# A change to a kernel

A Trainium2 kernel in Tile. Each change is traced through the code before it is run; then its result is given, and at the end why.

## The inputs

The reference program's inputs, by name, type and shape:

~~~text
x: float32 [64, 128, 512]
fside_16xSxS_0: float32 [16, 128, 128]
cond_64: float32 [64, 64]
mask_BxS_bk0: bool [64, 128]
mask_BxS_bf1: bool [64, 128]
L0_cond_g_in: float32 [512]
L0_cond_null_attn_bias: float32 [16]
L0_cond_Wq: float32 [512, 1024]
L0_cond_Wkv: float32 [512, 128]
L0_cond_Wo: float32 [1024, 512]
L0_cond_g_out: float32 [512]
L1_cond_g_norm: float32 [512]
L1_cond_Wq: float32 [512, 1024]
L1_cond_Wkv: float32 [512, 128]
L1_cond_q_scale: float32 [64]
L1_cond_k_scale: float32 [64]
L1_cond_null_attn_bias: float32 [16]
L1_cond_w0: float32 [1, 512]
L1_cond_b0: float32 [512]
L1_cond_g0: float32 [512]
L1_cond_w1: float32 [512, 512]
L1_cond_b1: float32 [512]
L1_cond_g1: float32 [512]
L1_cond_w2: float32 [512, 16]
L1_cond_b2: float32 [16]
L1_cond_Wout: float32 [1024, 512]
L1_cond_g_out: float32 [512]
~~~

## The kernel

This version passes the check below.

~~~python
from contextlib import ExitStack
import concourse.bass as bass
import concourse.tile as tile
from concourse import mybir
from concourse.masks import make_identity
from concourse._compat import with_exitstack
F32 = mybir.dt.float32
F32R = mybir.dt.float32r
I32 = mybir.dt.int32
U8 = mybir.dt.uint8
AF = mybir.ActivationFunctionType
ALU = mybir.AluOpType
AX = mybir.AxisListType
PSUM = bass.MemoryType.PSUM
P = 128
S = 128
DIM = 512
H = 16
DH = 64
NC = DIM // P
NP = H // 2
NQ = H * DH
VC, LC, KC, QC = 0, DH, DH + H, 2 * DH + H
WC = QC + NQ
BANKS = ((0, QC + 4 * DH), (QC + 4 * DH, 6 * DH), (QC + 10 * DH, 6 * DH))
MB = 2
EPS = 1e-5
NEG = -1e38
NORM2_MIN = 1e-24
ENGINES = {
    mybir.EngineType.PE,
    mybir.EngineType.DVE,
    mybir.EngineType.Activation,
    mybir.EngineType.Pool,
}
@with_exitstack
def tile_two_attention_layers(ctx: ExitStack, tc: tile.TileContext, a, out: bass.AP):
    nc = tc.nc
    x = a["x"]
    B = x.shape[0]
    def pool(name, bufs, **kw):
        return ctx.enter_context(tc.tile_pool(name=name, bufs=bufs, **kw))
    const = pool("const", 1)
    def cons(shape, name, dt=F32):
        return const.tile(shape, dt, tag=name, name=name)
    wts = pool("wts", 1)
    stg = pool("stg", 2)
    p1 = pool("p1", 1)
    p2 = pool("p2", 2)
    p4 = pool("p4", 4)
    ps_sim = pool("ps_sim", 2, space=PSUM)
    ps_tr = pool("ps_tr", 2, space=PSUM)
    ps_q = pool("ps_q", 3, space=PSUM)
    ps_y = pool("ps_y", 1, space=PSUM)
    pdr = pool("dram", 1, space=bass.MemoryType.DRAM)
    mid = pdr.tile([B, S, DIM], F32, tag="mid", name="mid")
    bias1 = pdr.tile([P, H, S], F32, tag="bias1", name="bias1")
    ident = cons([P, P], "ident")
    make_identity(nc, ident)
    neghalf = cons([P, 6], "neghalf")
    nc.gpsimd.memset(neghalf, -0.5)
    NB = 2
    kbh = [cons([P, 2, S], f"kbh{i}", F32R) for i in range(NB)]
    kbl = [cons([P, 2, S], f"kbl{i}", F32R) for i in range(NB)]
    a3s = [cons([P, 3, 32], f"a3{i}") for i in range(NB)]
    for i in range(NB):
        nc.gpsimd.memset(kbh[i].bitcast(F32), 0.0)
        nc.gpsimd.memset(kbl[i].bitcast(F32), 0.0)
        nc.gpsimd.memset(a3s[i], 0.0)
    names = (
        ("L0_cond_g_in", "L0_cond_Wq", "L0_cond_Wkv", "L0_cond_Wo", "L0_cond_g_out",
         "L0_cond_null_attn_bias"),
        ("L1_cond_g_norm", "L1_cond_Wq", "L1_cond_Wkv", "L1_cond_Wout", "L1_cond_g_out",
         "L1_cond_null_attn_bias"),
    )
    masks = (a["mask_BxS_bk0"], a["mask_BxS_bf1"])
    def pow_neghalf(t, n):
        nc.gpsimd.tensor_tensor(t, t, neghalf[:, 0:n], ALU.pow)
    def ln_stats(src):
        st = p4.tile([P, 6], F32, tag="st", name="st")
        nc.vector.bn_stats(st, src)
        mv = p4.tile([P, 2], F32, tag="mv", name="mv")
        nc.vector.bn_aggr(mv, st)
        rs = p4.tile([P, 1], F32, tag="rs", name="rs")
        nc.gpsimd.tensor_scalar_add(rs, mv[:, 1:2], EPS)
        pow_neghalf(rs, 1)
        return mv[:, 0:1], rs
    def split_lo(lo, src, hi):
        nc.vector.tensor_tensor(lo, src, hi.bitcast(F32), ALU.subtract)
    nk = cons([P, DH], "nk")
    nc.scalar.dma_start(out=nk, in_=a["cond_64"][0].partition_broadcast(P))
    nvcol = cons([P, 1], "nvcol")
    for t in range(2):
        nc.scalar.dma_start(out=nvcol[t * DH : (t + 1) * DH, :], in_=a["cond_64"][1][:, None])
    ks2 = cons([P, DH], "ks2")
    ksc = cons([P, DH], "ksc")
    nc.scalar.dma_start(out=ksc, in_=a["L1_cond_k_scale"].partition_broadcast(P))
    nc.scalar.dma_start(out=ks2, in_=a["L1_cond_q_scale"].partition_broadcast(P))
    nc.vector.scalar_tensor_tensor(ks2, ks2, 8.0, ksc, ALU.mult, ALU.mult)
    nk1 = cons([P, DH], "nk1")
    nn = cons([P, 1], "nn")
    nc.vector.tensor_tensor(nk1, nk, nk, ALU.mult)
    nc.vector.tensor_reduce(nn, nk1, AX.X, ALU.add)
    nc.gpsimd.tensor_scalar_max(nn, nn, NORM2_MIN)
    pow_neghalf(nn, 1)
    nc.vector.scalar_tensor_tensor(nk1, nk, nn, ks2, ALU.mult, ALU.mult)
    def prep_layer(L, w):
        g_in, Wq, Wkv, Wo, g_out, nb = (a[n] for n in names[L])
        key = nk if L == 0 else nk1
        raws = {}
        def first():
            w["gin"] = p1.tile([P, NC], F32, tag="gin", name="gin")
            with nc.allow_non_contiguous_dma(reason="512 gains, once"):
                nc.scalar.dma_start(out=w["gin"], in_=g_in.rearrange("(c p) -> p c", p=P))
            w["nbias"] = p2.tile([P, H], F32, tag="nbias", name="nbias")
            nc.scalar.dma_start(out=w["nbias"], in_=nb.partition_broadcast(P))
            w["wh"] = wts.tile([P, NC, WC], F32R, tag=f"wh{L}", name="wh")
            w["wl"] = wts.tile([P, NC, WC], F32R, tag=f"wl{L}", name="wl")
        def load(c):
            cs = slice(c * P, (c + 1) * P)
            raw = raws[c] = stg.tile([P, WC], F32, tag="stage", name="raw")
            nc.sync.dma_start(out=raw[:, QC:WC], in_=Wq[cs, :])
            nc.sync.dma_start(out=raw[:, KC:QC], in_=Wkv[cs, 0:DH])
            nc.sync.dma_start(out=raw[:, VC : VC + DH], in_=Wkv[cs, DH : 2 * DH])
        def gain(c):
            raw = raws[c]
            gc = w["gin"][:, c : c + 1]
            nc.vector.tensor_scalar(
                raw[:, QC:WC], raw[:, QC:WC], gc, DH**-0.5 if L == 0 else 1.0,
                ALU.mult, ALU.mult,
            )
            nc.vector.tensor_scalar_mul(raw[:, KC:QC], raw[:, KC:QC], gc)
            nc.vector.tensor_scalar_mul(raw[:, VC : VC + DH], raw[:, VC : VC + DH], gc)
        def null(c):
            raw = raws[c]
            for k in range(2):
                prod = p2.tile([P, NP, DH], F32, tag="h", name="prod")
                nc.gpsimd.tensor_tensor(
                    prod,
                    raw[:, QC + k * DIM : QC + (k + 1) * DIM].rearrange(
                        "p (h d) -> p h d", h=NP
                    ),
                    key[:, None, :].to_broadcast([P, NP, DH]),
                    ALU.mult,
                )
                nc.vector.tensor_reduce(
                    raw[:, LC + NP * k : LC + NP * (k + 1)], prod, AX.X, ALU.add
                )
        def high(c):
            nc.scalar.copy(w["wh"][:, c, :], raws[c])
        def low(c):
            split_lo(w["wl"][:, c, :], raws[c], w["wh"][:, c, :])
        steps = [(first,), (load, 0), (load, 1)]
        for c in range(NC):
            steps += [(gain, c), (null, c), (high, c), (low, c)]
            if c + 2 < NC:
                steps.append((load, c + 2))
        return steps
    def prep_out(L, w):
        Wo = a[names[L][3]].rearrange("(c p) m -> p c m", p=P)
        raws = {}
        tags = ("woh", "wol") if L == 0 else ("wh0", "wl0")
        def first():
            w["gout"] = p1.tile([P, DIM], F32, tag="gout", name="gout")
            nc.scalar.dma_start(out=w["gout"], in_=a[names[L][4]].partition_broadcast(P))
            w["woh"] = wts.tile([P, NP, DIM], F32R, tag=tags[0], name="woh")
            w["wol"] = wts.tile([P, NP, DIM], F32R, tag=tags[1], name="wol")
            nvst = w["nvst"] = p2.tile([P, NP * 98], F32, tag="pT", name="nvst")
            nc.gpsimd.memset(nvst, 0.0)
            for t in range(2):
                half = slice(t * DH, (t + 1) * DH)
                nc.vector.tensor_copy(
                    nvst[half, :].rearrange("p (a b) -> p a b", b=98)[:, :, t : t + 65 : 32],
                    nvcol[half, :, None].to_broadcast([DH, NP, 3]),
                )
            w["pn"] = ps_y.tile([96, DIM], F32, tag="y", name="pn")
        def load(m):
            raws[m] = stg.tile([P, 2, DIM], F32, tag="stage", name="rawo")
            nc.sync.dma_start(out=raws[m], in_=Wo[:, 2 * m : 2 * m + 2, :])
        def split(m):
            ms = slice(2 * m, 2 * m + 2)
            nc.scalar.copy(w["woh"][:, ms, :], raws[m])
            split_lo(w["wol"][:, ms, :], raws[m], w["woh"][:, ms, :])
        def null(m):
            for k in range(2):
                hp = 2 * m + k
                nc.tensor.matmul(
                    w["pn"], w["nvst"][:, hp * 96 : (hp + 1) * 96], raws[m][:, k, :],
                    start=(hp == 0), stop=(hp == NP - 1),
                )
        def last():
            w["nw"] = p1.tile([96, DIM], F32R, tag="nw", name="nw")
            nc.scalar.copy(w["nw"], w["pn"])
            split_lo(w["nw"][64:96, :], w["pn"][64:96, :], w["nw"][64:96, :])
        steps = [(first,), (load, 0), (load, 1)]
        for m in range(4):
            steps += [(split, m), (null, m)]
            if m + 2 < 4:
                steps.append((load, m + 2))
        return steps + [(last,)]
    def causal(bias, m):
        nc.gpsimd.affine_select(
            out=bias, in_=bias, compare_op=ALU.is_ge, fill=NEG, base=0,
            pattern=[[0, m], [-1, S]], channel_multiplier=1,
        )
    def prep_bias0(w):
        w["bias"] = wts.tile([P, H, S], F32, tag="bias", name="bias0")
        for m in range(4):
            ms = slice(4 * m, 4 * m + 4)
            nc.scalar.dma_start(
                out=w["bias"][:, ms, :],
                in_=a["fside_16xSxS_0"].rearrange("h i j -> i h j")[:, ms, :],
            )
            causal(w["bias"][:, ms, :], 4)
    def prep_bias1():
        d = {}
        def rows():
            big = wts.tile([P, 5, DIM], F32, tag="wh1", name="rows")
            for n, name in enumerate(("w0", "b0", "g0", "b1", "g1")):
                src = a[f"L1_cond_{name}"]
                if len(src.shape) == 2:
                    src = src[0]
                d[name] = big[:, n, :]
                nc.scalar.dma_start(out=d[name], in_=src.partition_broadcast(P))
            d["w1"] = wts.tile([P, NC, DIM], F32, tag="wl1", name="w1")
            nc.sync.dma_start(
                out=d["w1"], in_=a["L1_cond_w1"].rearrange("(c p) m -> p c m", p=P)
            )
            d["w2"] = cons([P, NC, H], "w2")
            nc.scalar.dma_start(
                out=d["w2"], in_=a["L1_cond_w2"].rearrange("(c p) m -> p c m", p=P)
            )
            d["b2"] = cons([H, 1], "b2")
            nc.scalar.dma_start(out=d["b2"], in_=a["L1_cond_b2"][:, None])
            for n in range(2):
                d["hT", n] = stg.tile([P, NC, 2 * P], F32, tag="stage", name="hT")
        def first(t):
            posi = p4.tile([P, 1], I32, tag="posi", name="posi")
            nc.gpsimd.iota(posi, [[0, 1]], base=S - 1 - t * P, channel_multiplier=-1)
            pos = p4.tile([P, 1], F32, tag="pos", name="pos")
            nc.vector.tensor_copy(pos, posi)
            d["h", t] = p2.tile([P, DIM], F32, tag="h", name="h0")
            nc.vector.scalar_tensor_tensor(
                d["h", t], d["w0"], pos, d["b0"], ALU.mult, ALU.add
            )
            d["stats", t] = ln_stats(d["h", t])
        def second(t):
            ps = d["ps"] = ps_q.tile([P, DIM], F32, tag="q", name="ps_h1")
            for c in range(NC):
                nc.tensor.matmul(
                    ps, d["hT", 0][:, c, t * P : (t + 1) * P], d["w1"][:, c, :],
                    start=(c == 0), stop=(c == NC - 1),
                )
            d["h", t] = p2.tile([P, DIM], F32, tag="h", name="h1")
            nc.vector.tensor_tensor(d["h", t], ps, d["b1"], ALU.add)
            d["stats", t] = ln_stats(d["h", t])
        def silu(n, t):
            mean, rs = d["stats", t]
            h = d["h", t]
            nc.vector.scalar_tensor_tensor(
                h, h, mean, d[f"g{n}"], ALU.subtract, ALU.mult
            )
            nc.vector.tensor_scalar_mul(h, h, rs)
            sg = p2.tile([P, DIM], F32, tag="yn", name="sg")
            nc.scalar.activation(sg, h, AF.Sigmoid)
            nc.vector.tensor_tensor(h, h, sg, ALU.mult)
        def turn(n, t):
            ps = ps_tr.tile([P, NC, P], F32, tag="tr", name="ps_hT")
            for c in range(NC):
                nc.tensor.transpose(ps[:, c, :], d["h", t][:, c * P : (c + 1) * P], ident)
            nc.vector.tensor_copy(d["hT", n][:, :, t * P : (t + 1) * P], ps)
        def table():
            pst = ps_q.tile([H, 2 * P], F32, tag="q", name="ps_table")
            for c in range(NC):
                nc.tensor.matmul(
                    pst, d["w2"][:, c, :], d["hT", 1][:, c, :],
                    start=(c == 0), stop=(c == NC - 1),
                )
            tb = p2.tile([H, 2 * P], F32, tag="h", name="table")
            nc.vector.tensor_scalar_add(tb, pst, d["b2"])
            scratch = pdr.tile([H, 2 * P], F32, tag="scratch", name="scratch")
            nc.sync.dma_start(out=scratch, in_=tb)
            d["flipped"] = wts.tile([P, H, S], F32, tag="wh1", name="flipped")
            nc.sync.dma_start(
                out=d["flipped"],
                in_=bass.AP(scratch.tensor, scratch.offset, [[1, P], [2 * P, H], [1, S]]),
            )
            rev = d["rev"] = p2.tile([P, P], F32, tag="h", name="rev")
            nc.gpsimd.memset(rev, 0.0)
            nc.gpsimd.affine_select(
                out=rev, in_=rev, compare_op=ALU.not_equal, fill=1.0, base=-(P - 1),
                pattern=[[1, P]], channel_multiplier=1,
            )
            d["bias"] = wts.tile([P, H, S], F32, tag="wl1", name="bias1")
        def reverse(m):
            ms = slice(4 * m, 4 * m + 4)
            ps = ps_tr.tile([P, 4, S], F32, tag="tr", name="ps_rev")
            nc.tensor.matmul(ps, d["rev"], d["flipped"][:, ms, :], start=True, stop=True)
            nc.vector.tensor_copy(d["bias"][:, ms, :], ps)
            causal(d["bias"][:, ms, :], 4)
            nc.sync.dma_start(out=bias1[:, ms, :], in_=d["bias"][:, ms, :])
        steps = [(rows,)]
        for n, f in enumerate((first, second)):
            for t in range(2):
                steps += [(f, t), (silu, n, t), (turn, n, t)]
        return steps + [(table,)] + [(reverse, m) for m in range(4)]
    madds = {}
    def mask_row(L, b):
        g = b // MB
        if (L, g) not in madds:
            mu8 = p2.tile([P, MB, S], U8, tag="mu8", name="mu8")
            nc.sync.dma_start(
                out=mu8.rearrange("p b s -> p (b s)"),
                in_=masks[L].rearrange("b s -> (b s)")[MB * g * S : MB * (g + 1) * S]
                .partition_broadcast(P),
            )
            madd = p2.tile([P, MB, S], F32, tag="madd", name="madd")
            nc.gpsimd.tensor_scalar(madd, mu8, -NEG, NEG, ALU.mult, ALU.add)
            madds[L, g] = madd
        return madds[L, g][:, b % MB, :]
    class Batch:
        def __init__(self, L, b, t):
            self.L, self.b, self.t = L, b, t
            self.src = (x if L == 0 else mid)[b]
        def load(self):
            self.x = p2.tile([P, DIM], F32, tag="x", name="x")
            nc.sync.dma_start(out=self.x, in_=self.src)
        def reload(self):
            self.xr = p2.tile([P, DIM], F32, tag="xr", name="xr")
            nc.sync.dma_start(out=self.xr, in_=self.src)
        def stats(self):
            self.mean, self.rs = ln_stats(self.x)
        def norm(self):
            nc.vector.tensor_scalar(
                self.x, self.x, self.mean, self.rs, ALU.subtract, ALU.mult
            )
        def norm_T(self):
            pt = ps_tr.tile([P, NC, P], F32, tag="tr", name="pt_x")
            for c in range(NC):
                nc.tensor.transpose(pt[:, c, :], self.x[:, c * P : (c + 1) * P], ident)
            self.xh = p1.tile([P, NC, P], F32R, tag="xh", name="xh")
            self.xl = p1.tile([P, NC, P], F32R, tag="xl", name="xl")
            nc.scalar.copy(self.xh, pt)
            split_lo(self.xl, pt, self.xh)
        def project(self, w):
            self.w = w
            self.q = p1.tile([P, NQ], F32, tag="q", name="q")
            self.pss, self.rn = [], []
            self.nln = p2.tile([P, H], F32, tag="nln", name="nln")
            steps = []
            def mm(n, k, lhs, rhs, c):
                n0, nn = BANKS[n]
                if k == 0:
                    self.pss.append(ps_q.tile([P, nn], F32, tag="q", name="pq"))
                nc.tensor.matmul(
                    self.pss[n], lhs[:, c, :], rhs[:, c, n0 : n0 + nn],
                    start=(k == 0), stop=(k == 3 * NC - 1),
                )
                if k == 3 * NC - 1:
                    self.take(n)
            for n in range(3):
                k = 0
                for c in range(NC):
                    for lhs, rhs in (
                        (self.xh, w["wh"]), (self.xh, w["wl"]), (self.xl, w["wh"])
                    ):
                        steps.append((mm, n, k, lhs, rhs, c))
                        k += 1
            return steps
        def heads(self, n):
            n0, nn = BANKS[n]
            h0, h1 = max(n0 - QC, 0) // DH, (n0 + nn - QC) // DH
            return h0, h1, nn - (h1 - h0) * DH
        def take(self, n):
            ps = self.pss[n]
            nn = BANKS[n][1]
            h0, h1, e = self.heads(n)
            if n == 0:
                self.v = p2.tile([P, DH], F32, tag="v", name="v")
                nc.scalar.copy(self.v, ps[:, VC : VC + DH])
                self.kd = p1.tile([P, 2, DH], F32, tag="kd", name="kd")
            if self.L == 0:
                nc.scalar.copy(self.q[:, h0 * DH : h1 * DH], ps[:, e:nn])
                if n == 0:
                    nc.vector.tensor_copy(
                        self.kd, ps[:, None, KC:QC].to_broadcast([P, 2, DH])
                    )
                    nc.vector.scalar_tensor_tensor(
                        self.nln, ps[:, LC:KC], -1.0, self.w["nbias"],
                        ALU.mult, ALU.subtract,
                    )
                return
            if n == 0:
                e = KC
            m = (nn - e) // DH
            sq = p2.tile([P, 6 * DH], F32, tag="sq", name="sq")
            nc.scalar.activation(sq[:, 0 : m * DH], ps[:, e:nn], AF.Square)
            rn = p4.tile([P, 6], F32, tag="rn", name="rn")
            self.rn.append(rn)
            nc.vector.tensor_reduce(
                rn[:, 0:m], sq[:, 0 : m * DH].rearrange("p (h d) -> p h d", d=DH),
                AX.X, ALU.add,
            )
            nc.gpsimd.tensor_scalar_max(rn[:, 0:m], rn[:, 0:m], NORM2_MIN)
            pow_neghalf(rn[:, 0:m], m)
        def scale(self, n):
            if self.L == 0:
                return
            ps, rn = self.pss[n], self.rn[n]
            h0, h1, e = self.heads(n)
            g = 1 if n == 0 else 0
            nh = h1 - h0
            if n == 0:
                nc.vector.scalar_tensor_tensor(
                    self.kd, ps[:, None, KC:QC].to_broadcast([P, 2, DH]), rn[:, 0:1],
                    ks2[:, None, :].to_broadcast([P, 2, DH]), ALU.mult, ALU.mult,
                )
                nc.vector.tensor_scalar_mul(self.nln, ps[:, LC:KC], -1.0)
            nc.vector.tensor_tensor(
                self.q[:, h0 * DH : h1 * DH].rearrange("p (h d) -> p h d", d=DH),
                ps[:, e : e + nh * DH].rearrange("p (h d) -> p h d", d=DH),
                rn[:, g : g + nh, None].to_broadcast([P, nh, DH]),
                ALU.mult,
            )
            nln = self.nln[:, h0:h1]
            nc.vector.tensor_tensor(nln, nln, rn[:, g : g + nh], ALU.mult)
            nc.vector.tensor_tensor(nln, nln, self.w["nbias"][:, h0:h1], ALU.subtract)
        def key_T(self):
            self.kh, self.kl = kbh[self.t % NB], kbl[self.t % NB]
            pk = ps_tr.tile([P, P], F32, tag="tr", name="pt_k")
            nc.tensor.transpose(pk, self.kd.rearrange("p t d -> p (t d)"), ident)
            for t in range(2):
                half = slice(t * DH, (t + 1) * DH)
                nc.scalar.copy(self.kh[half, t, :], pk[half, :])
            for t in range(2):
                half = slice(t * DH, (t + 1) * DH)
                split_lo(self.kl[half, t, :], pk[half, :], self.kh[half, t, :])
        def query_T(self, m):
            if m == 0:
                self.qh = p1.tile([P, NP, P], F32R, tag="qh", name="qh")
                self.ql = p1.tile([P, NP, P], F32R, tag="ql", name="ql")
            pt = ps_tr.tile([P, 4, P], F32, tag="tr", name="pt_q")
            for k in range(4):
                hp = 4 * m + k
                nc.tensor.transpose(pt[:, k, :], self.q[:, hp * P : (hp + 1) * P], ident)
            ms = slice(4 * m, 4 * m + 4)
            nc.scalar.copy(self.qh[:, ms, :], pt)
            split_lo(self.ql[:, ms, :], pt, self.qh[:, ms, :])
        def bias_mask(self, m):
            if m == 0:
                self.mrow = mask_row(self.L, self.b)
                self.bm = [None] * 4
            self.bm[m] = p1.tile([P, 4, S], F32, tag=f"bm{m}", name="bm")
            nc.gpsimd.tensor_tensor(
                self.bm[m], self.w["bias"][:, 4 * m : 4 * m + 4, :],
                self.mrow[:, None, :].to_broadcast([P, 4, S]), ALU.add,
            )
        def logits(self, m):
            if m == 0:
                self.s = [None] * 4
                self.mx = p2.tile([P, H], F32, tag="mx", name="mx")
                self.den = p2.tile([P, H], F32, tag="den", name="den")
                self.a3 = a3s[self.t % NB]
            ms = slice(4 * m, 4 * m + 4)
            mx = self.mx
            s = self.s[m] = p1.tile([P, 4, S + 1], F32, tag=f"s{m}", name="s")
            sim = ps_sim.tile([P, 4, S], F32, tag="sim", name="sim")
            for k in range(2):
                hp = 2 * m + k
                o = sim[:, 2 * k : 2 * k + 2, :]
                nc.tensor.matmul(o, self.qh[:, hp, :], self.kh, start=True, stop=False)
                nc.tensor.matmul(o, self.qh[:, hp, :], self.kl, start=False, stop=False)
                nc.tensor.matmul(o, self.ql[:, hp, :], self.kh, start=False, stop=True)
            nc.vector.tensor_scalar_mul(s[:, :, S], self.nln[:, ms], -1.0)
            for k in range(4):
                h = 4 * m + k
                nc.vector.tensor_tensor_reduce(
                    s[:, k, 0:S], sim[:, k, :], self.bm[m][:, k, :], 1.0, NEG,
                    ALU.add, ALU.max, mx[:, h : h + 1],
                )
            nc.vector.scalar_tensor_tensor(
                mx[:, ms], mx[:, ms], -1.0, self.nln[:, ms], ALU.mult, ALU.min
            )
        def exps(self, m):
            s = self.s[m]
            for k in range(4):
                h = 4 * m + k
                nc.scalar.activation(
                    s[:, k, :], s[:, k, :], AF.Exp, bias=self.mx[:, h : h + 1],
                    accum_out=self.den[:, h : h + 1],
                )
        def weigh(self, m):
            ms = slice(4 * m, 4 * m + 4)
            s, den = self.s[m], self.den
            nc.vector.reciprocal(den[:, ms], den[:, ms])
            nc.gpsimd.tensor_tensor(
                s, s, den[:, ms, None].to_broadcast([P, 4, S + 1]), ALU.mult
            )
            nc.gpsimd.tensor_copy(
                self.a3[:, :, ms], s[:, None, :, S].to_broadcast([P, 3, 4])
            )
        def weights_T(self, m):
            if m % 2 == 0:
                self.pT = p2.tile([P, 8, P], F32, tag="pT", name="pT")
            pt = ps_tr.tile([P, 4, P], F32, tag="tr", name="pt_p")
            for k in range(4):
                nc.tensor.transpose(pt[:, k, :], self.s[m][:, k, 0:S], ident)
            o = 4 * (m % 2)
            nc.scalar.copy(self.pT[:, o : o + 4, :], pt)
        def values(self, m):
            if m == 0:
                self.oh = p1.tile([P, NP, P], F32R, tag="oh", name="oh")
                self.ol = p1.tile([P, NP, P], F32R, tag="ol", name="ol")
            av = ps_tr.tile([P, 4, P], F32, tag="tr", name="av")
            for t in range(2):
                nc.tensor.matmul(
                    av[t * DH : (t + 1) * DH], self.v, self.pT[:, t::2, :],
                    start=True, stop=True,
                )
            ms = slice(4 * m, 4 * m + 4)
            nc.scalar.copy(self.oh[:, ms, :], av)
            split_lo(self.ol[:, ms, :], av, self.oh[:, ms, :])
        def null_T(self):
            pa = ps_tr.tile([96, P], F32, tag="tr", name="pt_a")
            nc.tensor.transpose(pa, self.a3.rearrange("p k h -> p (k h)"), ident)
            self.aT = p1.tile([96, P], F32R, tag="aT", name="aT")
            nc.scalar.copy(self.aT, pa)
            split_lo(self.aT[32:64, :], pa[32:64, :], self.aT[32:64, :])
        def output(self):
            w = self.w
            steps = []
            def mm(k, lhs, rhs):
                if k == 0:
                    self.y = ps_y.tile([P, DIM], F32, tag="y", name="y")
                nc.tensor.matmul(self.y, lhs, rhs, start=(k == 0), stop=(k == 3 * NP))
                if k == 3 * NP:
                    self.mean, self.rs = ln_stats(self.y)
            k = 0
            for c in range(NP):
                for lhs, rhs in (
                    (self.oh, w["woh"]), (self.oh, w["wol"]), (self.ol, w["woh"])
                ):
                    steps.append((mm, k, lhs[:, c, :], rhs[:, c, :]))
                    k += 1
            steps.append((mm, k, self.aT, w["nw"]))
            return steps
        def out_norm(self):
            self.yn = p2.tile([P, DIM], F32, tag="yn", name="yn")
            nc.vector.scalar_tensor_tensor(
                self.yn, self.y, self.mean, self.w["gout"], ALU.subtract, ALU.mult
            )
        def residual(self):
            yn = self.yn
            nc.vector.scalar_tensor_tensor(yn, yn, self.rs, self.xr, ALU.mult, ALU.add)
            nc.sync.dma_start(out=(mid if self.L == 0 else out)[self.b], in_=yn)
    def emit(steps, n=None):
        n = len(steps) if n is None else n
        for _ in range(min(n, len(steps))):
            f, *args = steps.pop(0)
            f(*args)
    items = [Batch(0, b, b) for b in range(B)] + [Batch(1, b, B + b) for b in range(B)]
    N = len(items)
    ws = ({}, {})
    def at(n):
        return items[n] if 0 <= n < N else None
    prep_bias0(ws[0])
    emit(prep_layer(0, ws[0]))
    emit(prep_out(0, ws[0]))
    later = {}
    def spread(steps, n, every):
        for k, step in enumerate(steps):
            later.setdefault(n + k // every, []).append(step)
    spread(prep_bias1(), 4, 1)
    spread(prep_layer(1, ws[1]), 30, 1)
    def bias_1():
        ws[1]["bias"] = wts.tile([P, H, S], F32, tag="bias", name="bias")
        nc.scalar.dma_start(out=ws[1]["bias"], in_=bias1)
    SLOTS = (
        (("d", "exps", 2), ("d", "weights_T", 0), ("e", "out_norm")),
        (("d", "logits", 3), ("d", "weigh", 2)),
        (("e", "residual"), ("d", "exps", 3), ("d", "weights_T", 1)),
        (("d", "values", 0),),
        (("d", "weigh", 3), ("d", "weights_T", 2)),
        (("b", "scale", 0), ("b", "bias_mask", 0)),
        (("d", "weights_T", 3), ("b", "bias_mask", 1)),
        (("b", "key_T"), ("d", "values", 1), ("d", "null_T")),
        (("b", "scale", 1), ("b", "bias_mask", 2), ("f", "stats"), ("b", "query_T", 0)),
        (("b", "bias_mask", 3), ("f", "norm")),
        (("b", "logits", 0),),
        (("b", "scale", 2), ("b", "exps", 0), ("b", "query_T", 1)),
        (("b", "weigh", 0), ("b", "logits", 1)),
        (("f", "norm_T"), ("b", "exps", 1)),
        (("b", "weigh", 1), ("b", "logits", 2)),
    )
    NB_SLOTS = 9
    with tc.manual_schedule(engines=ENGINES):
        for n in range(-1, N + 2):
            who = dict(b=at(n), d=at(n - 1), e=at(n - 2), f=at(n + 1))
            b, d = who["b"], who["d"]
            if n == -1:
                items[0].load()
            if at(n + 2):
                at(n + 2).load()
            if d:
                d.reload()
            emit(later.pop(n, []))
            mms = b.project(ws[b.L]) if b else []
            if n == B:
                bias_1()
            if n == B + 1:
                prep = prep_out(1, ws[1])
            for k, slot in enumerate(SLOTS):
                if n == B + 1 and k > 0:
                    emit(prep, 2 if k < NB_SLOTS - 1 else None)
                if k == NB_SLOTS:
                    emit(mms)
                    mms = d.output() if d else []
                for name, f, *args in slot:
                    if who[name]:
                        getattr(who[name], f)(*args)
                emit(mms, 4)
            emit(mms)
_INS = [
    "x", "fside_16xSxS_0", "cond_64", "mask_BxS_bk0", "mask_BxS_bf1",
    "L0_cond_g_in", "L0_cond_null_attn_bias", "L0_cond_Wq", "L0_cond_Wkv", "L0_cond_Wo",
    "L0_cond_g_out", "L1_cond_g_norm", "L1_cond_Wq", "L1_cond_Wkv", "L1_cond_q_scale",
    "L1_cond_k_scale", "L1_cond_null_attn_bias", "L1_cond_w0", "L1_cond_b0", "L1_cond_g0",
    "L1_cond_w1", "L1_cond_b1", "L1_cond_g1", "L1_cond_w2", "L1_cond_b2", "L1_cond_Wout",
    "L1_cond_g_out",
]
def kernel(**inputs):
    import numpy as _np
    import concourse.bacc as _bacc
    import concourse.tile as _tile
    from concourse import mybir as _mybir
    from concourse.bass_utils import run_bass_kernel_spmd as _run
    nc = _bacc.Bacc("TRN2", target_bir_lowering=False, num_devices=1)
    arrays, args = {}, {}
    for name in _INS:
        arr = _np.ascontiguousarray(inputs[name])
        arrays[f"in_{name}_dram"] = arr
        args[name] = nc.dram_tensor(
            f"in_{name}_dram", arr.shape, _mybir.dt.from_np(arr.dtype), kind="ExternalInput"
        ).ap()
    out = nc.dram_tensor(
        "out_0_dram", inputs["x"].shape, _mybir.dt.float32, kind="ExternalOutput"
    ).ap()
    with _tile.TileContext(nc) as tc:
        tile_two_attention_layers(tc, args, out)
    r = _run(nc, [arrays], core_ids=[0])
    return r.results[0]["out_0_dram"]
~~~

## The check

Each version is built for the chip and then run in the instruction-level simulator with its race detector on. The run must end, and the outputs must be finite and agree with the reference within bounds. A version can fail by a data race, a semaphore race, a deadlock, NaN or inf, wrong values, a read of memory that it has not written, or a refusal by the build. The simulator fills memory that was never written with NaN and refuses most reads of bytes that still belong to an earlier tile. Tile gives a tile its slot at its first write; tiles of one tag take their slots in the order in which the code first writes them, while other ready work may be reordered; a deadlock over slots is found when the kernel is built.

## Change 1, to the kernel above

~~~diff
--- before.py
+++ after.py
@@ -530,6 +530,8 @@
             w = self.w
             steps = []
             def mm(k, lhs, rhs):
+                if lhs is None:
+                    lhs = self.aT
                 if k == 0:
                     self.y = ps_y.tile([P, DIM], F32, tag="y", name="y")
                 nc.tensor.matmul(self.y, lhs, rhs, start=(k == 0), stop=(k == 3 * NP))
@@ -542,7 +544,7 @@
                 ):
                     steps.append((mm, k, lhs[:, c, :], rhs[:, c, :]))
                     k += 1
-            steps.append((mm, k, self.aT, w["nw"]))
+            steps.append((mm, k, None, w["nw"]))
             return steps
         def out_norm(self):
             self.yn = p2.tile([P, DIM], F32, tag="yn", name="yn")
@@ -575,24 +577,24 @@
     def bias_1():
         ws[1]["bias"] = wts.tile([P, H, S], F32, tag="bias", name="bias")
         nc.scalar.dma_start(out=ws[1]["bias"], in_=bias1)
-    SLOTS = (
-        (("d", "exps", 2), ("d", "weights_T", 0), ("e", "out_norm")),
-        (("d", "logits", 3), ("d", "weigh", 2)),
-        (("e", "residual"), ("d", "exps", 3), ("d", "weights_T", 1)),
-        (("d", "values", 0),),
-        (("d", "weigh", 3), ("d", "weights_T", 2)),
-        (("b", "scale", 0), ("b", "bias_mask", 0)),
-        (("d", "weights_T", 3), ("b", "bias_mask", 1)),
-        (("b", "key_T"), ("d", "values", 1), ("d", "null_T")),
-        (("b", "scale", 1), ("b", "bias_mask", 2), ("f", "stats"), ("b", "query_T", 0)),
-        (("b", "bias_mask", 3), ("f", "norm")),
-        (("b", "logits", 0),),
-        (("b", "scale", 2), ("b", "exps", 0), ("b", "query_T", 1)),
-        (("b", "weigh", 0), ("b", "logits", 1)),
-        (("f", "norm_T"), ("b", "exps", 1)),
-        (("b", "weigh", 1), ("b", "logits", 2)),
+    ORDER = (
+        ("d", "exps", 2), ("e", "out_norm"), ("mm", 4), ("d", "weights_T", 0),
+        ("mm", 4), ("d", "weigh", 2), ("e", "residual"), ("d", "logits", 3),
+        ("mm", 4), ("d", "weights_T", 1), ("d", "exps", 3),
+        ("mm", 4), ("d", "weights_T", 2),
+        ("mm", 4), ("b", "scale", 0), ("d", "weigh", 3), ("d", "values", 0), ("f", "stats"),
+        ("mm", 4), ("b", "key_T"),
+        ("mm", 4), ("d", "weights_T", 3), ("b", "scale", 1), ("b", "bias_mask", 0),
+        ("mm", 8), ("b", "query_T", 0), ("f", "norm"),
+        ("out", 2), ("d", "values", 1), ("b", "bias_mask", 1),
+        ("out", 4), ("b", "scale", 2), ("b", "logits", 0),
+        ("out", 2), ("d", "null_T"), ("b", "bias_mask", 2),
+        ("out", 2), ("b", "query_T", 1), ("b", "exps", 0), ("b", "bias_mask", 3),
+        ("out", 2), ("b", "logits", 1),
+        ("out", 4), ("f", "norm_T"), ("b", "weigh", 0), ("b", "exps", 1),
+        ("out", 4), ("b", "logits", 2), ("b", "weigh", 1),
+        ("out", 5),
     )
-    NB_SLOTS = 9
     with tc.manual_schedule(engines=ENGINES):
         for n in range(-1, N + 2):
             who = dict(b=at(n), d=at(n - 1), e=at(n - 2), f=at(n + 1))
@@ -604,22 +606,20 @@
             if d:
                 d.reload()
             emit(later.pop(n, []))
-            mms = b.project(ws[b.L]) if b else []
             if n == B:
                 bias_1()
-            if n == B + 1:
-                prep = prep_out(1, ws[1])
-            for k, slot in enumerate(SLOTS):
-                if n == B + 1 and k > 0:
-                    emit(prep, 2 if k < NB_SLOTS - 1 else None)
-                if k == NB_SLOTS:
-                    emit(mms)
-                    mms = d.output() if d else []
-                for name, f, *args in slot:
-                    if who[name]:
-                        getattr(who[name], f)(*args)
-                emit(mms, 4)
-            emit(mms)
+            prep = prep_out(1, ws[1]) if n == B + 1 else []
+            mms = dict(mm=b.project(ws[b.L]) if b else [], out=None)
+            for name, f, *args in ORDER:
+                if name in mms:
+                    if name == "mm" and f < 8:
+                        emit(prep, 3)
+                    if mms[name] is None:
+                        emit(prep)
+                        mms[name] = d.output() if d else []
+                    emit(mms[name], f)
+                elif who[name]:
+                    getattr(who[name], f)(*args)
 _INS = [
     "x", "fside_16xSxS_0", "cond_64", "mask_BxS_bk0", "mask_BxS_bf1",
     "L0_cond_g_in", "L0_cond_null_attn_bias", "L0_cond_Wq", "L0_cond_Wkv", "L0_cond_Wo",
~~~

### Trace

1. The diff in order.
 - `output`/`mm`: the aT operand is now looked up inside the step (`lhs = self.aT` when `lhs is None`). It touches tag `aT` and PSUM tag `y`.
 - `steps.append((mm, k, None, w["nw"]))`: same step, late binding.
 - `SLOTS` becomes `ORDER`. This moves method calls on b, d, e and f, and so touches tags `tr`, `q`, `sim`, `y`, `pT`, `oh`/`ol`, `s0..3`, `bm0..3`, `qh`/`ql` and the `a3`, `kbh`, `kbl` pairs.
 - The driver loop: `project` moves below `bias_1()`, `prep` is emitted 3 steps per small `mm`, and `d.output()` is built at the first `out` entry.

2. Late aT. `output()` builds 24 + 1 = 25 steps. The `out` entries are 2+4+2+2+2+4+4+5 = 25, so all are emitted. `null_T` comes after 2+4+2 = 8 steps, and step 25 runs in the last entry. `self.aT` is bound and written by then, and its two readers-to-be are ordered by the tile's data dependency. Closed by `("out", 2), ("d", "null_T")`.

3. Projection counts. `project` gives 3 × 12 = 36 steps, and the `mm` entries are seven 4s and one 8, also 36. Bank 0 closes at 12 (third `mm`), bank 1 at 24 (sixth), bank 2 at 36 (the 8). `scale 0` sits after 20, `scale 1` after 28, `scale 2` after 36, so each sees its `pss` and `rn`. `BANKS` gives heads 0–3, 4–9 and 10–15. `query_T 0` reads heads 0–7 (scales 0 and 1 done) and `query_T 1` reads 8–15 (scale 2 done). `logits 0..2` read `nln` after all three scales.

4. PSUM slots. Does tag `q`, 3 bufs, block? The next item's first tile can take the slot of the previous item's bank 0, whose last reader, `scale 0`, was emitted an iteration earlier. Tag `y`, 1 buf: `out_norm` of e precedes the first `mm`, hence precedes `pn` at n = B+1; `last` reads `pn` before d's `y` starts, because `emit(prep)` precedes `d.output()`. No cycle.

5. The single-buffer SBUF tiles. d's `logits 3` reads `qh`, `bm3`, `kbh`; b's `query_T 0` and `bias_mask 3` come later, and b's `key_T` uses the other `kbh` parity. `norm_T` of f rewrites `xh` after all 36 projections. b's `logits 0` rewrites `s0` after d's `weights_T 0`, and the same holds for s1 and s2. b's `weigh 0` writes the other `a3`. `oh` chunks 0–3 come from `values 0` and are read by output steps 1–12. Chunks 4–7 come from `values 1`, emitted after 2 output steps, ahead of step 13. These orders hold.

6. The weights chain of d. `weights_T` says `if m % 2 == 0: self.pT = p2.tile([P, 8, P], ...)`, then `nc.scalar.copy(self.pT[:, o : o + 4, :], pt)` with `o = 4 * (m % 2)`. `values` says `self.pT[:, t::2, :]` on whichever tile `self.pT` names at that moment. Before the change the order was T0, T1, values 0, T2, T3, values 1. In `ORDER` it is `weights_T 0`, `weights_T 1`, `weights_T 2`, then `("d", "weigh", 3), ("d", "values", 0)`, then `weights_T 3`, `values 1`.
 Is `self.pT` still the tile with heads 0–7 at `values 0`? By hand at n = 1, d = item 0:
 - T0: new tile A, planes 0–3 written with heads 0–3.
 - T1: A planes 4–7 written with heads 4–7.
 - T2: m % 2 = 0, `self.pT` becomes new tile B, planes 0–3 written with heads 8–11.
 - values 0: t = 0 reads B planes 0, 2, 4, 6; t = 1 reads B planes 1, 3, 5, 7. Planes 4–7 of B have had no write.
 - T3: writes B planes 4–7, after that read in program order.
 Tile A is never read by anyone.

7. Can dependency tracking rescue the read? It orders a read behind earlier writes in the traced code. The T3 write is traced later, so it is ordered after the read as a write-after-read. At n = 1 tag `pT` has 2 slots, already used by `nvst` of `prep_out(0)` and by A. B's planes 4–7 are bytes 2048–4095 of its slot, and they hold an earlier tile's bytes in either slot: A fills all 4096, while `nvst` fills 3136. Such a read is refused. It recurs for every d, items 0 to N−1. Had the read been let through, chunks 0–3 of `oh` would hold the wrong heads.

8. `prep` at n = B+1. The 14 steps go 3 per small `mm`: steps 1–12 in the first four, `null(3)` and `last` in the fifth. Now `nvst` is first written before T0's tile, and T2's copy comes before `null(3)` is emitted. Does B's slot wait form a cycle? A's last access is T1's copy, since nothing reads it, so its slot is free. Even if B waited for `nvst`, the wait would be on a TensorE matmul that reads `raws[3]` and `nvst`, and nothing traced between T2's copy and `null(3)` makes it depend on that ScalarE copy. No cycle.

9. Remaining tags. `x`, `xr` and `yn` have two buffers: `residual` of e reads its `xr` before the next reload, and `norm` of f follows its `stats`. The `st`/`mv`/`rs` tiles have 4 buffers; e's mean and rs are consumed in `out_norm` and `residual`, before f's `stats`. Nothing is lost. Operand types and memories of every call are unchanged.

10. Weighing. Slot cycles, space and PSUM orders show no fault at build time. The certain fault is `values 0` reading planes 4–7 of the fresh `pT` tile before `weights_T 3` writes them, first at n = 1, on every schedule. The wrong head planes 0–3 are the same mistake but would only show in the output comparison, later. The forecast is a refused read of bytes that the tile has not written.

Verdict before the run: it reads memory that it has not written, or goes out of bounds (chance of passing: 3 in 100).

### Result

The version read memory that it had not written, or went out of bounds.

~~~text
RuntimeError: Attempt to read data for sbuf tensor pT_495 (id: 84) accessed memory that's potentially conflicting with
  - nvst_212 (line 168, id: 40)
~~~

## Trying a fix

Steps 6 and 7 found this fault. The reader pT_495 (id 84) fits their tile B, read by `values 0` with planes 4–7 unwritten; nvst_212 (line 168, id 40) is the earlier tile in that slot. `values 0` must precede `weights_T 2`.

~~~diff
--- before.py
+++ after.py
@@ -582,6 +582,6 @@
         ("mm", 4), ("d", "weigh", 2), ("e", "residual"), ("d", "logits", 3),
         ("mm", 4), ("d", "weights_T", 1), ("d", "exps", 3),
-        ("mm", 4), ("d", "weights_T", 2),
-        ("mm", 4), ("b", "scale", 0), ("d", "weigh", 3), ("d", "values", 0), ("f", "stats"),
+        ("mm", 4), ("d", "values", 0), ("d", "weights_T", 2),
+        ("mm", 4), ("b", "scale", 0), ("d", "weigh", 3), ("f", "stats"),
         ("mm", 4), ("b", "key_T"),
         ("mm", 4), ("d", "weights_T", 3), ("b", "scale", 1), ("b", "bias_mask", 0),
~~~

`values 0` now reads the tile that `weights_T 0` and `weights_T 1` filled, and `values 1` the one filled by the other two. At n = B+1 tag `pT` has two slots for `nvst` and that tile; its last read now precedes the copy of `weights_T 2`, so no wait on `null(3)` arises. No tile or byte is added, and the counts stay 36 and 25. The remaining risk is a second fault elsewhere in `ORDER`, which a recount did not find. Chance of passing: 90 in 100.

The patched version passed the check.

The pass confirms that moving `values 0` ahead of `weights_T 2` cures the fault; the patched version was not run on a chip. It gives up one part of the change: the matmuls of `values 0` no longer follow `weights_T 2` and `weigh 3`. A separate tile reference for each pair of calls, in `weights_T` and `values`, would be another place to mend and would leave `ORDER` alone, so the order in the try's last sentence on the fault is required only while one attribute serves both pairs.

## Why change 1 failed

The deciding rule is in the code: a read goes to the tile that the attribute names when the call is traced. In the old `SLOTS`, `values 0` stood before `weights_T 2`, and this protected the same lines. A chip would be harmed too (not run): the code gives `values 0` heads 8–11 and stale bytes instead of heads 0–7.

The trace in hindsight. The forecast was right. Step 6 decided it by tracing the rebinding, and step 7 named the uncovered planes and both possible earlier tiles; the message settles on `nvst`.

Three details are false. Step 7: "they hold an earlier tile's bytes in either slot"; in the `nvst` slot that holds only for 2048–3135, and no printed `pT` tile had written 3136–4095 of that slot. Step 4 gives "`scale 0`" as last reader of bank 0; for layer 0 `scale` returns at once and `take` is last. Step 9: "reads its `xr` before the next reload"; `d.reload()` is traced before e's `residual` in the same iteration, and the two `xr` buffers keep them apart.

The wrong heads that step 7 named come from the same fault and are absent from the patched version.

To carry over. When a reordering of method calls moves a producer that rebinds an attribute ahead of a consumer of the old tile, check which tile the attribute names at each read and which of its planes are written by then.
